# A change to a kernel

A Trainium2 kernel in raw Bass. Each change is traced through the code before it is run; then its result is given, and at the end why.

## The inputs

From the reference program:

~~~python
kernel_name = 'mk_conv_seq_d2_conv_nhwc64_f43b41'
~~~

The reference program's inputs, by name, type and shape:

~~~text
x: float32 [8, 64, 64, 64]
L0_conv_wf: float32 [64, 8]
L0_conv_bf: float32 [8]
L0_conv_wg: float32 [64, 8]
L0_conv_bg: float32 [8]
L0_conv_wh: float32 [64, 64]
L0_conv_bh: float32 [64]
L0_conv_gamma: float32 []
L1_conv_Wq: float32 [64, 64]
L1_conv_bq: float32 [64]
L1_conv_Wk: float32 [64, 64]
L1_conv_bk: float32 [64]
L1_conv_Wv: float32 [64, 64]
L1_conv_bv: float32 [64]
L1_conv_gamma: float32 [1]
~~~

## The kernel

This version passes the check below. Parts that the changes do not touch are left out, as marked.

~~~python
import math
from contextlib import ExitStack
import concourse.bass as bass
from concourse import mybir
F32 = mybir.dt.float32
F16 = mybir.dt.float16
BF16 = mybir.dt.bfloat16
I32 = mybir.dt.int32
ALU = mybir.AluOpType
ACT = mybir.ActivationFunctionType
AX_X = mybir.AxisListType.X
ds = bass.ds
P = 128
BANK = 512
# ... lines 15 to 18 left out
def attention_pair_kernel(nc, x, wf, bf, wg, bg, wh, bh, gamma0, wq, bq, wk, bk, wv, bv, gamma1, out):
    B, H, W, C = x.shape
    N = H * W
    CK = wf.shape[1]
    T = N // P
    C1 = C + 1
    NQ = N // BANK
    CH = 2 * BANK
    NCH = N // CH
    BPC = CH // P
    KS = 9 * CK
    KM = KS + 3
    MROW = 64
    GFW = 2 * CK
    PW = GFW + C
    VW = C + 1
    TR = BANK // P
    RND = T // TR
    RT = T // BPC
    ATN = N // BANK
# ... lines 39 to 41 left out
    RING = 4
# ... lines 43 to 46 left out
    LOW = [{"dve": [0, 1], "pool": [2, 3]}, {"pool": [0, 1, 2]}]
# ... lines 48 to 51 left out
    FREE = 1
    assert N % (P * BPC) == 0 and C == 64 and CK == 8 and NCH == 4
    x_t = x.rearrange("b h w c -> b (h w) c").rearrange("b (p t) c -> b p t c", p=P)
    out_t = out.rearrange("b h w c -> b (h w) c").rearrange("b (p t) c -> b p t c", p=P)
    with ExitStack() as ctx:
        def sb(name, shape, dt):
            return ctx.enter_context(nc.sbuf_tensor(name, shape, dt))
        def sem(name):
# ... lines 60 to 71 stand in the diff
        bound_in = sb("bound_in", [C1, 1], F32)
        gammas = sb("gammas", [P, 2], F32)
# ... lines 74 to 80 stand in the diff
        piece = [sb(f"piece{k}", [P, T, GFW], BF16) for k in range(3)]
        g_stack = sb("g_stack", [P, 2, T, KM + 1], BF16)
        f_stack = sb("f_stack", [P, T, KM + 1], BF16)
        g_tr = sb("g_tr", [KM, 2, N], BF16)
        f_tr = sb("f_tr", [KM, 2, N], BF16)
        tile_max = sb("tile_max", [P, BPC, ATN], F32)
        row_max0 = sb("row_max0", [P, BPC], F32)
        max_rest = sb("max_rest", [P, BPC], F32)
        inv_sum0 = sb("inv_sum0", [P, 2, BPC // 2], F32)
        inv_gam0 = sb("inv_gam0", [P, 2, BPC // 2], F32)
        att0 = sb("att0", [P, BPC, C], F32)
        probs = sb("probs", [P, RING, CH], F32)
        e_high = sb("e_high", [P, U1, CH], F16)
        e_whole = sb("e_whole", [P, U1 // 4, CH], F32)
        e_low = sb("e_low", [P, U1, CH], F16)
        h_high = sb("h_high", [P, 2, T, VW], F16)
        h_low = sb("h_low", [P, 2, T, C], F16)
# ... lines 98 to 102 left out
        v_up = sb("v_up", [P, 2], F32)
        gam_down0 = sb("gam_down0", [P, 2], F32)
        gam_down1 = sb("gam_down1", [P, 1], F32)
        q_split = sb("q_split", [P, N], F16)
        k_high = sb("k_high", [P, N], F16)
        k_low = sb("k_low", [P, N], F16)
        v1 = sb("v1", [P, T, C], F32)
        v_scaled = sb("v_scaled", [P, 2, NCH, C], F32)
        v_high = sb("v_high", [P, 2, NCH, C], F16)
        v_low = sb("v_low", [P, 2, NCH, C], F16)
# ... lines 113 to 122 left out
        row_max1 = sb("row_max1", [P, 2], F32)
        below_max = sb("below_max", [P, 2, NCH], F32)
        chunk_w = sb("chunk_w", [P, 2, NCH], F32)
        part_sum = sb("part_sum", [P, 2, NCH], F32)
        part_scr = sb("part_scr", [P, NCH], F32)
# ... lines 128 to 135 stand in the diff
        pj_ps, pj_act, pj_dve = sem("pj_ps"), sem("pj_act"), sem("pj_dve")
        piece_ready, g_stacked, f_stacked = sem("piece_ready"), sem("g_stacked"), sem("f_stacked")
        ft_ps, gt_ps, ft_sb, gt_sb = sem("ft_ps"), sem("gt_ps"), sem("ft_sb"), sem("gt_sb")
        a_ready, a_used = sem("a_ready"), sem("a_used")
        max_split, mrow_ps, mrow_sb = sem("max_split"), sem("mrow_ps"), sem("mrow_sb")
        st_ready, exp0_done, pv0_done = sem("st_ready"), sem("exp0_done"), sem("pv0_done")
        att0_ready, x_mid_ready = sem("att0_ready"), sem("x_mid_ready")
# ... lines 143 to 148 stand in the diff
        high_by = {"act": sem("high_by_act"), "pool": sem("high_by_pool")}
        low_by = {"dve": sem("low_by_dve"), "pool": sem("low_by_pool")}
        v_abs_ready, v_top_ready = ([sem(f"{n}_{layer}") for layer in range(2)] for n in ("v_abs_ready", "v_top_ready"))
        h_scale_ready = sem("h_scale_ready")
        h_scaled_ready, h_high_ready, h_low_ready = sem("h_scaled_ready"), sem("h_high_ready"), sem("h_low_ready")
# ... lines 154 to 160 stand in the diff
        def loads(image, early=False):
            return image + 1 if early else image * 2
        def half_of_blocks(r, odd):
            return x_tr[0:C, r * CH:(r + 1) * CH].rearrange("c (k a n) -> c k a n", a=2, n=P)[:, :, odd, :]
        def part_done(table, sems, layer, image, k4, u, wraps_back=0):
# ... lines 166 to 172 left out
        def wait_low(eng, layer, image, k4, u, ago=0):
            done, count = part_done(LOW, low_by, layer, image, k4, u, ago)
            eng.wait_ge(done, count + FREE_LOW)
        def split_high(copy, slot, u):
            return copy(e_high[:, slot, :], probs[:, u % RING, :])
        def split_low(subtract, slot, u):
# ... lines 179 to 221 stand in the diff
            nc.gpsimd.memset(ident[:], 0.0).then_inc(ident_zero, 1)
            pool.wait_ge(ident_zero, 1)
            nc.gpsimd.affine_select(out=ident[:], in_=ident[:], compare_op=ALU.not_equal, fill=1.0, base=0,
                                    pattern=[[-1, P]], channel_multiplier=1).then_inc(ident_f, 1)
# ... lines 226 to 229 left out
            nc.gpsimd.memset(proj[:, :, PW:PW + 1], 1.0).then_inc(const_ready, 1)
# ... lines 231 to 240 left out
            for n, (free, by) in enumerate(((y_ready, FREE), (att0_ready, FREE), (x_mid_ready, FREE), (y_stored, 16 * FREE),
                                               (h_low_ready, FREE))):
                nc.gpsimd.memset(credit[:, 8 + n:9 + n], 0.0).then_inc(free, by)
            nc.gpsimd.memset(zeros[:], 0.0).then_inc(const_ready, 1)
            nc.gpsimd.memset(h_high[:, :, :, C:VW], 1.0).then_inc(const_ready, 1)
            pool.wait_ge(const_ready, 10)
            def largest_value(image, layer):
                pool.wait_ge(v_abs_ready[layer], image + 1)
                pool.sem_inc(pool_go, 1)
                nc.gpsimd.partition_all_reduce(v_top[:, layer:layer + 1], v_abs[:, layer:layer + 1], P,
                                               bass.bass_isa.ReduceOp.max).then_inc(v_top_ready[layer], 1)
            def split(layer, image, k, k4, u, slot):
                high, low = u % 4 in HIGH[layer]["pool"], u % 4 in LOW[layer]["pool"]
                step = image * STEPS0 + k
                if high:
                    pool.wait_ge(*((exp0_done, step + 1 + FREE_ST) if layer == 0 else (exp1_done, step + 1 + FREE_S1)))
                    pool.wait_ge(pv0_done if layer == 0 else pv1_done, step + 1)
                    pool.sem_inc(pool_go, 1)
                    split_high(lambda o, i: nc.gpsimd.tensor_scalar(o, i, 1.0, 0.0, ALU.mult, ALU.add), slot, u
# ... lines 260 to 266 left out
            def stack_g(image, par):
                for k in range(3):
                    pool.wait_ge(piece_ready, image * 3 + k + 1)
                    dst = g_stack[:, par, :, 3 * CK * k:3 * CK * (k + 1)].rearrange("p t (r c) -> p t r c", r=3)
# ... lines 271 to 302 stand in the diff
        def _(pe):
            def transposes(image, layer, src):
                for r in range(RT):
                    if layer == 1:
                        pe.wait_ge(x_mid_ready, image * NCH + r + 1 + FREE)
                    for k in range(BPC // 2):
                        t = r * BPC + 2 * k
                        mm = nc.tensor.transpose(score_banks[:, r, k * P:(k + 1) * P],
                                                 src[:, t:t + 2, :].rearrange("p a c -> p (a c)"), ident[:, :])
# ... lines 312 to 318 stand in the diff
                for r in range(RND):
                    if r >= 4:
                        pe.wait_ge(pj_act if r % 2 == 0 else pj_dve, image * (RND // 2) + (r - 4) // 2 + 1)
                    for k in range(TR):
                        t = r * TR + k
                        mm = nc.tensor.matmul(score_banks[:, r % 4, k * P:k * P + PW], x_tr[:, t * P:(t + 1) * P],
                                              w0[:, :], start=True, stop=True)
# ... lines 326 to 333 stand in the diff
                            pe.wait_ge(stacked, (image + 1) * 3)
                        if r >= 2:
                            pe.wait_ge(used, image * NCH + r - 1)
                        bank = sum_banks[0:KM, 2 * (r % 2) + which, :].bitcast(BF16)
                        rows = KM if which == 0 else KS
                        for k in range(BPC):
                            t = r * BPC + k
                            blk = src[:, t, 0:rows] if which == 0 else src[:, par, t, 0:rows]
                            mm = nc.tensor.transpose(bank[0:rows, k * P:(k + 1) * P], blk, ident_b[:, :])
                        mm.then_inc(ready, 1)
            def max_pass_tile(image, par, blk, j):
                tile = image * ATS + blk * ATN + j
                pe.wait_ge(a_used, tile + 1)
                nc.tensor.matmul(sum_banks[:, 2 + j % 2, :], g_tr[0:KS, par, ds(blk * P, P)],
                                 f_tr[0:KS, par, j * BANK:(j + 1) * BANK], start=True, stop=True).then_inc(a_ready, 1)
            def max_rows(image, par, q):
                pe.wait_ge(max_split, image * NCH + q + 1)
                for k in range(BPC):
                    mm = nc.tensor.matmul(sum_banks[0:KM, 2 + k // 4, (k % 4) * P:(k % 4 + 1) * P],
                                          g_stack[:, par, q * BPC + k, 0:KM], ident_b[:, :], start=True, stop=True)
                mm.then_inc(mrow_ps, 1)
            def scores0(image, par, q, i, u):
                step = image * NCH * T + q * T + i
                pe.wait_ge(exp0_done, step + 1)
                for h in range(2):
                    mm = nc.tensor.matmul(score_banks[:, 2 * (u % 2) + h, :], f_tr[0:KM, par, ds(i * P, P)],
                                          g_tr[0:KM, par, ds(q * CH + h * BANK, BANK)], start=True, stop=True)
                mm.then_inc(st_ready, 1)
            def products(low_slot, bank_of, width, pitch, highs, lows):
                for n in range(BPC):
                    bank, o = bank_of(n)
                    for e in (e_high, e_low):
                        for v in (highs, lows):
                            mm = nc.tensor.matmul(sum_banks[:, bank, o:o + v.shape[-1]], e[:, low_slot, n * P:(n + 1) * P],
                                                  v, start=False, stop=True, skip_group_check=True)
# ... lines 369 to 375 stand in the diff
                products(u % U0, lambda n: (n // 4, (n % 4) * VW), VW, VW,
                         h_high[:, par, i, :], h_low[:, par, i, :]).then_inc(pv0_done, 1)
            def chunk0(image, par, q, ahead):
                pe.wait_ge(exp1_done, image * STEPS1 + FREE_S1)
                pe.wait_ge(mrow_sb, image * NCH + q + 1)
                def steps(t, first):
                    for u in range(U0):
                        i = t * U0 + u
                        scores0(image, par, q, i, u)
                        if first and u == 0:
                            pe.wait_ge(y_ready, image * NCH + FREE)
                        for j in range(2 * (u % 4), 2 * (u % 4) + 2):
                            max_pass_tile(*ahead[:2], ahead[2] * BPC + t * (U0 // 4) + u // 4, j)
                        if first and u == LAG0:
                            pe.wait_ge(att0_ready, image * NCH + q + FREE)
                            pe.wait_ge(h_low_ready, (image + 1) * NCH + FREE)
                            open_sums(2)
                        if not first or u >= LAG0:
# ... lines 394 to 397 left out
                for i in range(T - LAG0, T):
                    values0(image, par, q, i, q * (T // 4) + i // 4, i)
                    if i == T - LAG0 + 1:
                        max_rows(*ahead)
            def scores1(image, i, k, u):
                pe.wait_ge(exp1_done, image * STEPS1 + k + 1)
                for h in range(2):
                    col = (u % NCH) * CH + h * BANK
                    bank = score_banks[:, 2 * (u % 2) + h, :]
                    nc.tensor.matmul(bank, q_split[:, ds(i * P, P)], k_high[:, col:col + BANK], start=True, stop=False)
                    mm = nc.tensor.matmul(bank, q_split[:, ds(i * P, P)], k_low[:, col:col + BANK],
                                          start=False, stop=True)
                mm.then_inc(s_ready, 1)
            def values1(image, i, k4, u):
# ... lines 412 to 414 left out
                if j == WHOLE:
                    pe.wait_ge(exp1_done, image * STEPS1 + k4 * 4 + j + 1 + FREE_S1)
                    for n in range(BPC):
                        mm = nc.tensor.matmul(sum_banks[:, j, n * C:(n + 1) * C], e_whole[:, u // 4, n * P:(n + 1) * P],
# ... lines 419 to 427 left out
            pe.wait_ge(w_in, 16 * N_W)
# ... lines 429 to 433 left out
            with pe.Fori(0, BPC) as blk:
# ... lines 435 to 437 left out
            with pe.Fori(0, B) as image:
# ... lines 439 to 446 left out
                for r in range(NCH):
                    for k in range(BPC):
                        t = r * BPC + k
                        mm = nc.tensor.matmul(score_banks[:, r, k * C:(k + 1) * C], x_tr[:, t * P:(t + 1) * P],
                                              w1v[:, :], start=True, stop=True)
                    mm.then_inc(v1_ps, 1)
                pe.wait_ge(bound_sent, image + 1)
# ... lines 454 to 474 stand in the diff
                            pe.wait_ge(gt_sb, (image + 3) * NCH)
                            open_sums(NCH)
                        if not first or u >= LAG1:
                            v = u - LAG1
# ... lines 479 to 485 left out
        def _(act):
            def transposed(image, layer):
                for r in range(RT):
                    act.wait_ge(xt_ps[layer], image * RT + r + 1)
                    nc.scalar.copy(half_of_blocks(r, 0), score_banks[0:C, r, :].rearrange("c (k n) -> c k n", n=P)
                                   ).then_inc(xt_act[layer], 1)
            def max_rows(image, par, q):
                act.wait_ge(mrow_ps, image * NCH + q + 1)
                nc.scalar.copy(g_tr[MROW:KM, par, ds(q * CH, CH)].rearrange("p (a n) -> p a n", a=2),
                               sum_banks[MROW:KM, 2:4, :]).then_inc(mrow_sb, 1)
            def chunk0(image, q, ahead):
                with act.Fori(0, T // U0) as t:
                    for u in range(U0):
# ... lines 499 to 502 left out
                        nc.scalar.activation(probs[:, u % RING, :].rearrange("p (a n) -> p a n", a=2),
                                             score_banks[:, 2 * (u % 2):2 * (u % 2) + 2, :],
                                             ACT.Exp, bias=log_up[:, 0:1]).then_inc(exp0_done, 1)
                        if u % 4 in HIGH[0]["act"]:
                            act.wait_ge(exp0_done, step + 1 + FREE_ST)
                            act.wait_ge(pv0_done, step + 1)
                            split_high(nc.scalar.copy, u, u).then_inc(high_by["act"], 1)
                max_rows(*ahead)
            def project0(image):
                transposed(image, 0)
                for r in range(0, RND, 2):
                    act.wait_ge(pj_ps, image * RND + r + 1)
                    nc.scalar.copy(proj[:, r * TR:(r + 1) * TR, 0:PW],
                                   score_banks[:, r % 4, :].rearrange("p (k n) -> p k n", k=TR)[:, :, 0:PW]
                                   ).then_inc(pj_act, 1)
            def stack_f(image):
                for k in range(3):
                    act.wait_ge(piece_ready, image * 3 + k + 1)
# ... lines 521 to 547 stand in the diff
                with act.Fori(0, NCH - 1) as q:
                    chunk0(image, q, (image, par, q + 1))
                chunk0(image, NCH - 1, (image + 1, next_par, 0))
                project0(image + 2)
                transposed(image, 1)
                stack_f(image + 2)
                for r in range(NCH):
# ... lines 555 to 566 stand in the diff
                        k4 = t * 2 + u // 4
                        act.wait_ge(bias_ready, step + 1)
                        if u % 4 == WHOLE:
                            act.wait_ge(pv1_done, step + 1)
                            dst = e_whole[:, u // 4, :]
                        else:
                            wait_low(act, 1, image, k4, u, ago=1)
                            dst = probs[:, u % RING, :]
                        nc.scalar.activation(dst.rearrange("p (a n) -> p a n", a=2),
                                             score_banks[:, 2 * (u % 2):2 * (u % 2) + 2, :],
                                             ACT.Exp, bias=exp_bias[:, u:u + 1], scale=down[:, 0:1],
                                             accum_out=part_sum[:, u // NCH, u % NCH:u % NCH + 1]
                                             ).then_inc(exp1_done, 1)
                        if u % 4 in HIGH[1]["act"]:
                            act.wait_ge(exp1_done, step + 1 + FREE_S1)
                            act.wait_ge(pv1_done, step + 1)
                            split_high(nc.scalar.copy, u, u).then_inc(high_by["act"], 1)
# ... lines 584 to 589 left out
        def _(dve):
            class Chain:
                base, n = 0, 0
                def link(self, ins):
                    ins.then_inc(dve_step, 1)
                    self.n += 1
                    dve.wait_ge(dve_step, self.base + self.n)
            chain = Chain()
# ... lines 598 to 604 stand in the diff
            LINK_BOUND, LINK_CHUNK, LINK_BELOW, LINK_W = 13, 1, 1, 5
            LINK_BLOCK = NCH * LINK_CHUNK + LINK_BELOW + LINK_W
            L0 = NCH * (LINK_MAX + LINK_ATT)
            BETWEEN = LINK_PIECES + LINK_BOUND
            PER_IMAGE = L0 + BETWEEN + T * LINK_BLOCK
            def transposed(image, layer):
                for r in range(RT):
                    dve.wait_ge(xt_ps[layer], image * RT + r + 1)
                    nc.vector.tensor_copy(half_of_blocks(r, 1), score_banks[C:P, r, :]
                                          .rearrange("c (k n) -> c k n", n=P)).then_inc(xt_dve[layer], 1)
            def block_max(image, blk, slot, js):
                for j in js:
                    dve.wait_ge(a_ready, image * ATS + blk * ATN + j + 1)
                    nc.vector.reduce_max(tile_max[:, slot, j:j + 1], sum_banks[:, 2 + j % 2, :], AX_X
                                         ).then_inc(a_used, 1)
            def steps0(image, q, ahead):
                with dve.Fori(0, T // U0) as t:
                    for u in range(U0):
                        slot = t * (U0 // 4) + u // 4
                        block_max(ahead[0], ahead[2] * BPC + slot, slot, range(2 * (u % 4), 2 * (u % 4) + 2))
# ... lines 625 to 629 left out
            def image_scale(image, layer, extra, gam_down):
                col = slice(layer, layer + 1)
                dve.wait_ge(v_top_ready[layer], image + 1)
                chain.link(nc.vector.tensor_scalar(v_top1[:, col], v_top[:, col], 2.0 ** -100, None, ALU.max))
                chain.link(nc.vector.tensor_scalar(v_pow2[:, col].bitcast(I32), v_top1[:, col].bitcast(I32),
                                                   EXPONENT_BITS, None, ALU.bitwise_and))
                chain.link(nc.vector.reciprocal(v_inv[:, col], v_pow2[:, col]))
                chain.link(nc.vector.tensor_scalar(gam_down, v_pow2[:, col], gammas[:, col],
                                                   2.0 ** (extra - HALF_TOP), ALU.mult, ALU.mult))
                up_ = nc.vector.tensor_scalar(v_up[:, col], v_inv[:, col], 2.0 ** (HALF_TOP - extra), None, ALU.mult)
                if layer == 0:
                    up_.then_inc(h_scale_ready, 1)
                else:
                    chain.link(up_)
            def split_max(image, par, q):
                dve.wait_ge(a_used, image * ATS + (q + 1) * BPC * ATN + FREE_A)
                blocks = ds(q * BPC, BPC)
                chain.link(nc.vector.reduce_max(row_max0[:, :], tile_max[:, :, :], AX_X))
                chain.link(nc.vector.tensor_scalar(g_stack[:, par, blocks, KS], row_max0[:, :], -1.0, None, ALU.mult))
                chain.link(nc.vector.scalar_tensor_tensor(max_rest[:, :], row_max0[:, :], -1.0,
                                                          g_stack[:, par, blocks, KS], ALU.mult, ALU.subtract))
                chain.link(nc.vector.tensor_copy(g_stack[:, par, blocks, KS + 1], max_rest[:, :]))
                nc.vector.tensor_tensor(g_stack[:, par, blocks, KS + 2], max_rest[:, :], g_stack[:, par, blocks, KS + 1],
                                        ALU.subtract).then_inc(max_split, 1)
            def attention0(image, par, q):
                dve.wait_ge(pv0_done, image * NCH * T + (q + 1) * T + FREE_E0)
                dve.wait_ge(x_mid_ready, image * NCH + q + FREE)
                sums = sum_banks[:, 0:2, 0:4 * VW].rearrange("p a (k c) -> p a k c", c=VW)
                chain.link(nc.vector.reciprocal(inv_sum0[:, :, :], sums[:, :, :, C]))
                chain.link(nc.vector.tensor_scalar(inv_gam0[:, :, :], inv_sum0[:, :, :], gam_down0[:, ds(par, 1)], None, ALU.mult))
                nc.vector.tensor_tensor(att0[:, :, :].rearrange("p (a k) c -> p a k c", a=2), sums[:, :, :, 0:C],
                                        inv_gam0[:, :, :].unsqueeze(3).to_broadcast([P, 2, BPC // 2, C]),
                                        ALU.mult).then_inc(att0_ready, 1)
            def rebase(value):
                chain.base, chain.n = value, 0
            def project0(image):
                transposed(image, 0)
                for r in range(1, RND, 2):
                    dve.wait_ge(pj_ps, image * RND + r + 1)
                    nc.vector.tensor_copy(proj[:, r * TR:(r + 1) * TR, 0:PW],
                                          score_banks[:, r % 4, :].rearrange("p (k n) -> p k n", k=TR)[:, :, 0:PW]
                                          ).then_inc(pj_dve, 1)
            def pieces(image):
                dve.wait_ge(pj_dve, (image + 1) * (RND // 2))
                dve.wait_ge(pj_act, (image + 1) * (RND // 2))
                src = proj[:, :, 0:GFW]
                for k in range(3):
                    nc.vector.tensor_copy(piece[k][:, :, :], src).then_inc(piece_ready, 1)
                    if k < 2:
                        dve.wait_ge(piece_ready, image * 3 + k + 1)
                        chain.link(nc.vector.tensor_tensor(src, src, piece[k][:, :, :], ALU.subtract))
# ... lines 681 to 688 stand in the diff
            dve.wait_ge(const_ready, 10)
            with dve.Fori(0, 2) as image:
                rebase(image * LINK_PIECES + START)
                project0(image)
                pieces(image)
                largest_h()
                transposed_g(image, image % 2)
                image_scale(image, 0, 0, gam_down0[:, ds(image, 1)])
                assert chain.n == LINK_PIECES
            rebase(START + 2 * LINK_PIECES)
            with dve.Fori(0, BPC) as blk:
# ... lines 700 to 702 left out
            with dve.Fori(0, B) as image:
                start = image * PER_IMAGE + START
                par, next_par = image % 2, (image + 1) % 2
                with dve.Fori(0, NCH - 1) as q:
# ... lines 707 to 710 left out
                    assert chain.n == LINK_MAX + LINK_ATT
# ... lines 712 to 714 left out
                attention0(image, par, NCH - 1)
                rebase(start + L0)
                project0(image + 2)
                pieces(image + 2)
                transposed(image, 1)
# ... lines 720 to 725 stand in the diff
                                                   None, ALU.bitwise_and))
                chain.link(nc.vector.reciprocal(inv_pow2[:, :], pow2[:, :]))
                chain.link(nc.vector.tensor_scalar(up[:, :], inv_pow2[:, :], 2.0 ** HALF_TOP, None, ALU.mult))
                chain.link(nc.vector.tensor_scalar(down1[:, :], pow2[:, :], 2.0 ** -HALF_TOP, None, ALU.mult))
                chain.link(nc.vector.tensor_tensor(down[:, :], down1[:, :], down1[:, :], ALU.mult))
# ... lines 731 to 751 stand in the diff
                    dve.wait_ge(chunk_w_ready, image * T + i + 1)
                    dve.wait_ge(exp1_done, image * STEPS1 + (i + 1) * NCH + FREE_S1)
                    chain.link(nc.vector.tensor_tensor_reduce(
                        out=part_scr[:, :], in0=part_sum[:, par, :], in1=chunk_w[:, par, :], scale=1.0, scalar=0.0,
                        op0=ALU.mult, op1=ALU.add, accum_out=row_sum1[:, par:par + 1]))
                    chain.link(nc.vector.reciprocal(inv_sum1[:, par:par + 1], row_sum1[:, par:par + 1]))
                    chain.link(nc.vector.tensor_scalar(norm_w[:, par, :], chunk_w[:, par, :], inv_sum1[:, par:par + 1],
                                                       v_up[:, 1:2], ALU.mult, ALU.mult))
                def weigh_values(i, par):
                    dve.wait_ge(pv1_done, image * NCH * T + i * NCH + FREE_E1 - NCH)
                    chain.link(nc.vector.tensor_tensor(v_scaled[:, par, :, :],
                                                       v1[:, i, :].unsqueeze(1).to_broadcast([P, NCH, C]),
                                                       norm_w[:, par, :].unsqueeze(2).to_broadcast([P, NCH, C]), ALU.mult))
                def split_values(par):
                    chain.link(nc.vector.tensor_copy(v_high[:, par, :, :], v_scaled[:, par, :, :]))
                    nc.vector.tensor_tensor(v_low[:, par, :, :], v_scaled[:, par, :, :], v_high[:, par, :, :],
                                            ALU.subtract).then_inc(v_split_ready, 1)
                def steps1(t, first):
                    for u in range(U1):
# ... lines 771 to 773 left out
                        chain.link(nc.vector.reduce_max(chunk_max[:, par, j:j + 1],
                                                        score_banks[:, 2 * (u % 2):2 * (u % 2) + 2, :]
                                                        .rearrange("p a n -> p (a n)"), AX_X))
                        nc.vector.tensor_scalar(exp_bias[:, u:u + 1], chunk_max[:, par, j:j + 1], neg_down[:, 0:1],
                                                LOG_UP, ALU.mult, ALU.add).then_inc(bias_ready, 1)
                        if j == NCH - 1:
                            chain.link(nc.vector.reduce_max(row_max1[:, par:par + 1], chunk_max[:, par, :], AX_X))
                            nc.vector.tensor_scalar(below_max[:, par, :], chunk_max[:, par, :],
                                                    row_max1[:, par:par + 1], down[:, 0:1], ALU.subtract, ALU.mult
                                                    ).then_inc(below_ready, 1)
                        if not (first and par == 0):
# ... lines 785 to 793 left out
                with dve.Fori(1, T // 2) as t:
                    rebase(main + t * (2 * LINK_BLOCK) - LINK_W)
                    steps1(t, False)
                    assert chain.n == 2 * LINK_BLOCK
# ... lines 798 to 802 left out
                for j in range(NCH):
                    blocks = slice(j * BPC, (j + 1) * BPC)
                    nc.vector.scalar_tensor_tensor(
                        out=x_mid[:, blocks, :].rearrange("p k c -> p (k c)"), in0=sum_banks[:, j, :],
                        scalar=gam_down1[:, :], in1=x_mid[:, blocks, :].rearrange("p k c -> p (k c)"),
                        op0=ALU.mult, op1=ALU.add).then_inc(y_ready, 1)
# ... lines 809 to 826 left out
~~~

## The check

Each version is built for the chip and then run in the instruction-level simulator with its race detector on. The run must end, and the outputs must be finite and agree with the reference within bounds. A version can fail by a data race, a semaphore race, a deadlock, NaN or inf, wrong values, a read of memory that it has not written, or a refusal by the build. The simulator fills memory that was never written with NaN and refuses most reads of bytes that still belong to an earlier tile.

## Change 1, to the kernel above

~~~diff
--- before.py
+++ after.py
@@ -60,12 +60,12 @@
             return ctx.enter_context(nc.semaphore(name))
         score_banks = ctx.enter_context(nc.psum_tensor("score_banks", [P, 4, BANK], F32))
         sum_banks = ctx.enter_context(nc.psum_tensor("sum_banks", [P, 4, BANK], F32))
-        x_in = sb("x_in", [P, T, C], F32)
+        x_in = sb("x_in", [P, T + BPC, C], F32)
         x_mid = sb("x_mid", [P, T, C], F32)
         x_tr = sb("x_tr", [C1, N], F32)
         w0 = sb("w0", [C1, PW], F32)
-        w1 = sb("w1", [C1, 4, C], F32)
-        w1s = sb("w1s", [C1, 4 * C], F32)
+        w1 = sb("w1", [C1, 2, C], F32)
+        w1s = sb("w1s", [C1, 2 * C], F32)
         w1v = sb("w1v", [C1, C], F32)
         w_row = sb("w_row", [C1, 1], F32)
         x_abs = sb("x_abs", [C1, 1], F32)
@@ -74,7 +74,7 @@
         ident = sb("ident", [P, P], F32)
         ident_b = sb("ident_b", [P, P], BF16)
         ones = sb("ones", [C1, 1], F32)
-        zeros = sb("zeros", [P, BANK], F16)
+        zeros = sb("zeros", [P, P], F16)
         ones_b = sb("ones_b", [P, 1], BF16)
         credit = sb("credit", [P, 13], F32)
         proj = sb("proj", [P, T, PW + 1], F32)
@@ -128,8 +128,7 @@
         row_sum1 = sb("row_sum1", [P, 2], F32)
         inv_sum1 = sb("inv_sum1", [P, 2], F32)
         norm_w = sb("norm_w", [P, 2, NCH], F32)
-        w_in, y_stored = sem("w_in"), sem("y_stored")
-        x_loaded, x_last_loaded = sem("x_loaded"), sem("x_last_loaded")
+        w_in, x_loaded, y_stored = sem("w_in"), sem("x_loaded"), sem("y_stored")
         ident_zero, ident_f, ident_ready, const_ready = sem("ident_zero"), sem("ident_f"), sem("ident_ready"), sem("const_ready")
         w_ready = sem("w_ready")
         xt_ps, xt_act, xt_dve = ([sem(f"{n}_{layer}") for layer in range(2)] for n in ("xt_ps", "xt_act", "xt_dve"))
@@ -143,6 +142,7 @@
         bound_sent, bound_ps, w1s_ready = sem("bound_sent"), sem("bound_ps"), sem("w1s_ready")
         v1_ps, v1_sb = sem("v1_ps"), sem("v1_sb")
         qk_ps, high_done, low_done = sem("qk_ps"), sem("high_done"), sem("low_done")
+        k_copied = [sem(f"k_copied_{j}") for j in range(NCH)]
         s_ready, bias_ready, exp1_done, pv1_done = sem("s_ready"), sem("bias_ready"), sem("exp1_done"), sem("pv1_done")
         below_ready, chunk_w_ready, y_ready = sem("below_ready"), sem("chunk_w_ready"), sem("y_ready")
         dve_step = sem("dve_step")
@@ -154,7 +154,7 @@
         v_split_ready = sem("v_split_ready")
         pool_go = sem("pool_go")
         block = ctx.enter_context(nc.Block())
-        N_W = 18
+        N_W = 14
         def wait_x_tr(eng, image, layer):
             eng.wait_ge(xt_act[layer], (image + 1) * RT)
             eng.wait_ge(xt_dve[layer], (image + 1) * RT)
@@ -179,43 +179,41 @@
             return subtract(e_low[:, slot, :], probs[:, u % RING, :], e_high[:, slot, :], ALU.subtract)
         @block.sync
         def _(sp):
-            LAST = T - BPC
-            def load(image):
-                sp.dma_start(x_in[:, 0:LAST, :], x_t[image, :, 0:LAST, :]).then_inc(x_loaded, 16)
-                sp.dma_start(x_in[:, LAST:T, :], x_t[image, :, LAST:T, :]).then_inc(x_last_loaded, 16)
+            def load(image, first_block):
+                sp.dma_start(x_in[:, first_block:first_block + T, :], x_t[image]).then_inc(x_loaded, 16)
             for col, w_, b_ in ((0, wg, bg), (CK, wf, bf), (GFW, wh, bh)):
                 n = w_.shape[1]
                 sp.dma_start(w0[0:C, col:col + n], w_).then_inc(w_in, 16)
                 sp.dma_start(w0[C:C1, col:col + n], b_.unsqueeze(0)).then_inc(w_in, 16)
-            load(0)
-            for k, w_, b_ in ((0, wq, bq), (1, wq, bq), (2, wk, bk), (3, wk, bk)):
+            load(0, 0)
+            for k, w_, b_ in ((0, wq, bq), (1, wk, bk)):
                 sp.dma_start(w1[0:C, k, :], w_).then_inc(w_in, 16)
-                if k % 2 == 0:
-                    continue
-                sp.dma_start(w1[C:C1, k - 1, :], b_.unsqueeze(0)).then_inc(w_in, 16)
                 sp.dma_start(w1[C:C1, k, :], b_.unsqueeze(0)).then_inc(w_in, 16)
             sp.dma_start(w1v[0:C, :], wv).then_inc(w_in, 16)
             sp.dma_start(w1v[C:C1, :], bv.unsqueeze(0)).then_inc(w_in, 16)
             sp.dma_start(gammas[:, 0:1], gamma0.partition_broadcast(P)).then_inc(w_in, 16)
             sp.dma_start(gammas[:, 1:2], gamma1.partition_broadcast(P)).then_inc(w_in, 16)
             sp.wait_ge(xt_ps[0], RT)
-            load(1 % B)
+            load(1 % B, 0)
             sp.wait_ge(xt_ps[0], 2 * RT)
-            load(0)
+            load(0, BPC)
             with sp.Fori(0, B) as image:
-                ahead = (image + 2) % B
+                ahead, following = (image + 2) % B, (image + 1) % B
                 sp.wait_ge(x_mid_ready, image * NCH + NCH - 1 + FREE)
-                sp.dma_start(x_in[:, 0:LAST, :], x_t[ahead, :, 0:LAST, :]).then_inc(x_loaded, 16)
+                load(ahead, 0)
+                sp.wait_ge(xt_ps[0], (image + 3) * RT)
                 sp.wait_ge(x_mid_ready, image * NCH + NCH + FREE)
-                sp.dma_start(x_in[:, LAST:T, :], x_t[ahead, :, LAST:T, :]).then_inc(x_last_loaded, 16)
-                sp.wait_ge(xt_ps[0], (image + 3) * RT)
-                load((image + 1) % B)
+                load(following, BPC)
+                for j in range(NCH):
+                    cols = slice(j * CH, (j + 1) * CH)
+                    for part, done in ((k_high, high_done), (k_low, low_done)):
+                        sp.wait_ge(done, 2 * (image * NQ + (j + 1) * (CH // BANK)))
+                        sp.dma_start(part[0:C, cols], part[C:P, cols]).then_inc(k_copied[j], 16)
                 for j in range(NCH):
                     sp.wait_ge(y_ready, image * NCH + j + 1 + FREE)
                     sp.dma_start(out_t[image, :, j * BPC:(j + 1) * BPC, :],
                                  x_mid[:, j * BPC:(j + 1) * BPC, :]).then_inc(y_stored, 16)
             sp.wait_ge(x_loaded, (3 + 2 * B) * 16)
-            sp.wait_ge(x_last_loaded, (3 + 2 * B) * 16)
             sp.wait_ge(y_stored, 16 * (NCH * B + FREE))
         @block.gpsimd
         def _(pool):
@@ -271,32 +269,32 @@
                     src = piece[k][:, :, 0:CK].unsqueeze(2).to_broadcast([P, T, 3, CK])
                     one = ones_b[:, :].unsqueeze(2).unsqueeze(3).to_broadcast([P, T, 3, CK])
                     nc.gpsimd.tensor_tensor(dst, src, one, ALU.mult).then_inc(g_stacked, 1)
-            def low_values(image, par):
-                for r in range(NCH):
-                    blocks = slice(r * BPC, (r + 1) * BPC)
-                    pool.wait_ge(h_high_ready, image * NCH + r + 1)
-                    nc.gpsimd.tensor_tensor(h_low[:, par, blocks, :], proj[:, blocks, GFW:PW],
-                                            h_high[:, par, blocks, 0:C], ALU.subtract).then_inc(h_low_ready, 1)
+            def low_values(image, par, r):
+                blocks = slice(r * BPC, (r + 1) * BPC)
+                pool.wait_ge(h_high_ready, image * NCH + r + 1)
+                nc.gpsimd.tensor_tensor(h_low[:, par, blocks, :], proj[:, blocks, GFW:PW],
+                                        h_high[:, par, blocks, 0:C], ALU.subtract).then_inc(h_low_ready, 1)
             with pool.Fori(0, 2) as image:
                 stack_g(image, image % 2)
                 largest_value(image, 0)
-                low_values(image, image % 2)
+                for r in range(NCH):
+                    low_values(image, image % 2, r)
             with pool.Fori(0, B) as image:
                 with pool.Fori(0, NCH) as q:
                     with pool.Fori(0, T // U0) as t:
                         for u in range(U0):
                             split(0, image, q * T + t * U0 + u, q * (T // 4) + t * (U0 // 4) + u // 4, u, u)
                     pool.wait_ge(x_loaded, 16 * (2 * image + 3))
-                    pool.wait_ge(x_last_loaded, 16 * (2 * image + 3))
                     pool.wait_ge(y_stored, (image * NCH + FREE) * 16)
                     pool.wait_ge(att0_ready, image * NCH + q + 1 + FREE)
                     nc.gpsimd.tensor_tensor(x_mid[:, ds(q * BPC, BPC), :], att0[:, :, :],
-                                            x_in[:, ds(q * BPC, BPC), :], ALU.add).then_inc(x_mid_ready, 1)
+                                            x_in[:, ds(q * BPC + BPC, BPC), :], ALU.add).then_inc(x_mid_ready, 1)
                 par = image % 2
                 stack_g(image + 2, par)
                 largest_value(image + 2, 0)
                 largest_value(image, 1)
-                low_values(image + 2, par)
+                for r in range(NCH):
+                    low_values(image + 2, par, r)
                 with pool.Fori(0, T // 2) as t:
                     steps1(image, t)
         @block.tensor
@@ -312,7 +310,6 @@
                     mm.then_inc(xt_ps[layer], 1)
             def project0(image, early):
                 pe.wait_ge(x_loaded, 16 * loads(image, early))
-                pe.wait_ge(x_last_loaded, 16 * loads(image, early))
                 transposes(image, 0, x_in)
                 wait_x_tr(pe, image, 0)
                 pe.wait_ge(h_low_ready, image * NCH + FREE)
@@ -326,8 +323,8 @@
                     mm.then_inc(pj_ps, 1)
                 pe.wait_ge(pj_act, (image + 1) * (RND // 2))
                 pe.wait_ge(pj_dve, (image + 1) * (RND // 2))
-            def transpose_stacks(image, par):
-                for r in range(NCH):
+            def transpose_stacks(image, par, rounds=range(NCH)):
+                for r in rounds:
                     for src, stacked, used, ready, which in ((f_stack, f_stacked, ft_sb, ft_ps, 0),
                                                              (g_stack, g_stacked, gt_sb, gt_ps, 1)):
                         if r == 0:
@@ -369,7 +366,8 @@
                 return mm
             def open_sums(banks):
                 for j in range(banks):
-                    nc.tensor.matmul(sum_banks[:, j, :], zeros[:, 0:P], zeros[:, :], start=True, stop=True,
+                    nc.tensor.matmul(sum_banks[:, j, :], zeros[:, :],
+                                     zeros[:, :].unsqueeze(1).to_broadcast([P, BANK // P, P]), start=True, stop=True,
                                      skip_group_check=True)
             def values0(image, par, q, i, k4, u):
                 wait_low(pe, 0, image, k4, u)
@@ -454,21 +452,22 @@
                 nc.tensor.matmul(sum_banks[:, 0, 0:1], bound_in[:, :].to_broadcast([C1, P]), ones[:, :],
                                  start=True, stop=True).then_inc(bound_ps, 1)
                 pe.wait_ge(w1s_ready, image + 1)
-                for c in range(2 * NQ):
+                pe.wait_ge(mrow_sb, (image + 1) * NCH + 1)
+                pe.wait_ge(att0_ready, (image + 1) * NCH + FREE)
+                for c in range(NQ):
                     if c < 4:
                         pe.wait_ge(v1_sb, image * NCH + c + 1)
                     else:
-                        pe.wait_ge(low_done, image * 2 * NQ + c - 3)
-                    side = 1 - c % 2
-                    nc.tensor.matmul(score_banks[:, c % 4, :], w1s[:, side * 2 * C:(side + 1) * 2 * C],
-                                     x_tr[:, (c // 2) * BANK:(c // 2 + 1) * BANK],
+                        pe.wait_ge(low_done, 2 * (image * NQ + c - 3))
+                    nc.tensor.matmul(score_banks[:, c % 4, :], w1s[:, :], x_tr[:, c * BANK:(c + 1) * BANK],
                                      start=True, stop=True).then_inc(qk_ps, 1)
-                pe.wait_ge(mrow_sb, (image + 1) * NCH + 1)
-                pe.wait_ge(att0_ready, (image + 1) * NCH + FREE)
-                transpose_stacks(image + 2, par)
-                pe.wait_ge(low_done, (image + 1) * 2 * NQ)
+                    if c % 2 == 1:
+                        transpose_stacks(image + 2, par, [c // 2])
+                pe.wait_ge(low_done, 2 * (image + 1) * NQ)
                 def steps1(t, first):
                     for u in range(U1):
+                        if first and u < NCH:
+                            pe.wait_ge(k_copied[u], 32 * (image + 1))
                         scores1(image, t * 2 + u // NCH, t * U1 + u, u)
                         if first and u == LAG1:
                             pe.wait_ge(ft_sb, (image + 3) * NCH)
@@ -521,27 +520,29 @@
                     dst = f_stack[:, :, 0:KS].rearrange("p t (r k c) -> p t r k c", r=3, k=3)[:, :, :, k, :]
                     src = piece[k][:, :, CK:GFW].unsqueeze(2).to_broadcast([P, T, 3, CK])
                     nc.scalar.copy(dst, src).then_inc(f_stacked, 1)
-            def transposed_f(image, par):
-                for r in range(NCH):
+            def transposed_f(image, par, rounds=range(NCH)):
+                for r in rounds:
                     act.wait_ge(ft_ps, image * NCH + r + 1)
                     nc.scalar.copy(f_tr[0:KM, par, r * CH:(r + 1) * CH],
                                    sum_banks[0:KM, 2 * (r % 2), :].bitcast(BF16)).then_inc(ft_sb, 1)
-            def high_values(image, par):
-                for r in range(NCH):
-                    blocks = slice(r * BPC, (r + 1) * BPC)
-                    act.wait_ge(h_scale_ready, image + 1)
-                    nc.scalar.activation(proj[:, blocks, GFW:PW], proj[:, blocks, GFW:PW], ACT.Copy,
-                                         scale=v_up[:, 0:1]).then_inc(h_scaled_ready, 1)
-                for r in range(NCH):
-                    blocks = slice(r * BPC, (r + 1) * BPC)
-                    act.wait_ge(h_scaled_ready, image * NCH + r + 1)
-                    nc.scalar.copy(h_high[:, par, blocks, 0:C], proj[:, blocks, GFW:PW]).then_inc(h_high_ready, 1)
+            def scale_values(image, r):
+                blocks = slice(r * BPC, (r + 1) * BPC)
+                act.wait_ge(h_scale_ready, image + 1)
+                nc.scalar.activation(proj[:, blocks, GFW:PW], proj[:, blocks, GFW:PW], ACT.Copy,
+                                     scale=v_up[:, 0:1]).then_inc(h_scaled_ready, 1)
+            def high_values(image, par, r):
+                blocks = slice(r * BPC, (r + 1) * BPC)
+                act.wait_ge(h_scaled_ready, image * NCH + r + 1)
+                nc.scalar.copy(h_high[:, par, blocks, 0:C], proj[:, blocks, GFW:PW]).then_inc(h_high_ready, 1)
             act.wait_ge(const_ready, 10)
             with act.Fori(0, 2) as image:
                 project0(image)
                 stack_f(image)
                 transposed_f(image, image % 2)
-                high_values(image, image % 2)
+                for r in range(NCH):
+                    scale_values(image, r)
+                for r in range(NCH):
+                    high_values(image, image % 2, r)
             max_rows(0, 0, 0)
             with act.Fori(0, B) as image:
                 par, next_par = image % 2, (image + 1) % 2
@@ -555,12 +556,16 @@
                     act.wait_ge(v1_ps, image * NCH + r + 1)
                     nc.scalar.copy(v1[:, r * BPC:(r + 1) * BPC, :],
                                    score_banks[:, r, :].rearrange("p (k c) -> p k c", k=BPC)).then_inc(v1_sb, 1)
-                for c in range(2 * NQ):
-                    act.wait_ge(qk_ps, image * 2 * NQ + c + 1)
-                    dst = (k_high if c % 2 == 0 else q_split)[:, (c // 2) * BANK:(c // 2 + 1) * BANK]
-                    nc.scalar.copy(dst, score_banks[:, c % 4, :]).then_inc(high_done, 1)
-                transposed_f(image + 2, par)
-                high_values(image + 2, par)
+                for c in range(NQ):
+                    act.wait_ge(qk_ps, image * NQ + c + 1)
+                    for dst, rows in ((q_split, slice(0, C)), (k_high, slice(C, P))):
+                        nc.scalar.copy(dst[rows, c * BANK:(c + 1) * BANK], score_banks[rows, c % 4, :]
+                                       ).then_inc(high_done, 1)
+                    if c % 2 == 0:
+                        scale_values(image + 2, c // 2)
+                    else:
+                        transposed_f(image + 2, par, [c // 2])
+                        high_values(image + 2, par, c // 2)
                 with act.Fori(0, T // 2) as t:
                     for u in range(U1):
                         step = image * STEPS1 + t * U1 + u
@@ -598,7 +603,7 @@
             nc.vector.memset(x_tr[C:C1, :], 1.0).then_inc(const_ready, 1)
             nc.vector.memset(x_abs[C:C1, :], 1.0).then_inc(const_ready, 1)
             dve.wait_ge(w_in, 16 * N_W)
-            chain.link(nc.vector.tensor_reduce(w_row[:, :], w1[:, 0:4:2, :], mybir.AxisListType.XY, ALU.add,
+            chain.link(nc.vector.tensor_reduce(w_row[:, :], w1[:, :, :], mybir.AxisListType.XY, ALU.add,
                                                apply_absolute_value=True))
             START = chain.n
             LINK_PIECES, LINK_MAX, LINK_ATT = 6, 4, 2
@@ -681,8 +686,8 @@
             def largest_h():
                 nc.vector.tensor_reduce(v_abs[:, 0:1], proj[:, :, GFW:PW], mybir.AxisListType.XY, ALU.max,
                                         apply_absolute_value=True).then_inc(v_abs_ready[0], 1)
-            def transposed_g(image, par):
-                for r in range(NCH):
+            def transposed_g(image, par, rounds=range(NCH)):
+                for r in rounds:
                     dve.wait_ge(gt_ps, image * NCH + r + 1)
                     nc.vector.tensor_copy(g_tr[0:KS, par, r * CH:(r + 1) * CH],
                                           sum_banks[0:KS, 2 * (r % 2) + 1, :].bitcast(BF16)).then_inc(gt_sb, 1)
@@ -720,6 +725,8 @@
                 wait_x_tr(dve, image, 1)
                 chain.link(nc.vector.tensor_reduce(x_abs[0:C, :], x_tr[0:C, :], AX_X, ALU.max, apply_absolute_value=True))
                 nc.vector.tensor_tensor(bound_in[:, :], x_abs[:, :], w_row[:, :], ALU.mult).then_inc(bound_sent, 1)
+                largest_h()
+                image_scale(image + 2, 0, 0, gam_down0[:, ds(par, 1)])
                 dve.wait_ge(bound_ps, image + 1)
                 chain.link(nc.vector.tensor_scalar(bound[:, :], sum_banks[:, 0, 0:1], 2.0 ** -100, None, ALU.max))
                 chain.link(nc.vector.tensor_scalar(pow2[:, :].bitcast(I32), bound[:, :].bitcast(I32), EXPONENT_BITS,
@@ -731,21 +738,18 @@
                 chain.link(nc.vector.tensor_scalar(neg_down[:, :], down[:, :], -1.0, None, ALU.mult))
                 nc.vector.tensor_scalar(w1s[:, :], w1[:, :, :].rearrange("p a c -> p (a c)"), up[0:C1, 0:1], None,
                                         ALU.mult).then_inc(w1s_ready, 1)
-                largest_h()
-                for c in range(2 * NQ):
-                    dve.wait_ge(high_done, image * 2 * NQ + c + 1)
-                    cols = slice((c // 2) * BANK, (c // 2 + 1) * BANK)
-                    if c % 2 == 0:
-                        nc.vector.tensor_tensor(k_low[:, cols], score_banks[:, c % 4, :], k_high[:, cols],
-                                                ALU.subtract).then_inc(low_done, 1)
-                    else:
-                        nc.vector.tensor_tensor(q_split[C:P, cols], score_banks[C:P, c % 4, :], q_split[C:P, cols],
-                                                ALU.subtract).then_inc(low_done, 1)
                 dve.wait_ge(v1_sb, (image + 1) * NCH)
                 nc.vector.tensor_reduce(v_abs[:, 1:2], v1[:, :, :], mybir.AxisListType.XY, ALU.max,
                                         apply_absolute_value=True).then_inc(v_abs_ready[1], 1)
-                transposed_g(image + 2, par)
-                image_scale(image + 2, 0, 0, gam_down0[:, ds(par, 1)])
+                for c in range(NQ):
+                    dve.wait_ge(high_done, 2 * (image * NQ + c + 1))
+                    cols = slice(c * BANK, (c + 1) * BANK)
+                    nc.vector.tensor_tensor(q_split[C:P, cols], score_banks[0:C, c % 4, :], q_split[0:C, cols],
+                                            ALU.subtract).then_inc(low_done, 1)
+                    nc.vector.tensor_tensor(k_low[C:P, cols], score_banks[C:P, c % 4, :], k_high[C:P, cols],
+                                            ALU.subtract).then_inc(low_done, 1)
+                    if c % 2 == 1:
+                        transposed_g(image + 2, par, [c // 2])
                 image_scale(image, 1, -EXP_UP, gam_down1[:, :])
                 assert chain.n == BETWEEN
                 def weigh_chunks(i, par):
~~~

### Trace

1. The hunks in order.
- Buffers: `x_in` grows to T+BPC blocks; `w1` and `w1s` are halved; `zeros` becomes [P, P].
- Semaphores: `x_last_loaded` goes, four `k_copied[j]` arrive, `N_W` goes 18 to 14.
- SP: `load(image, first_block)` places an image at block 0 or BPC. New DMAs copy `k_high`/`k_low` rows C:P to rows 0:C.
- Pool: `low_values` per r; the residual is read at `q*BPC + BPC`.
- PE: one wait removed; `transpose_stacks` by rounds; `open_sums` moving operand broadcast; NQ projections instead of 2·NQ, with transposes between; a wait on `k_copied[u]`.
- ACT: `scale_values` and `high_values` split and interleaved; two half-partition copies per c.
- DVE: `w_row` over all of `w1`; `largest_h` and layer-0 `image_scale` earlier; the low parts rewritten.

2. Sizes. The assert gives NCH=4, so N=4096, T=32, BPC=8, CH=1024, NQ=8, RT=4. SBUF change per partition: x_in +2048, w1 −512, w1s −512, zeros −768, net +256 bytes. Growth is small, and some buffers are left out.

3. Weight count. Six for w0, 2·2 for w1, two for w1v and two gammas give 14, equal to `N_W`. `w_row` formerly summed copies 0 and 2, one q and one k; it now sums both slots, giving the same value. Both `w1` slots receive rows 0:C and C:C1 before the wait on 14·16.

4. Can a load overwrite `x_in` blocks still being read? In image 0, pool reads blocks 8–15, 16–23, 24–31, then 32–39. `load(ahead, 0)` writes 0–31 after `x_mid_ready` reaches 3+FREE, so three readers are done and the last reads only 32–39. The layer-0 transposes read 0–31. `load(following, BPC)` writes 8–39 after `xt_ps[0]` reaches (image+3)·4 and after the fourth x_mid. Neither reader remains.

5. Does one `x_loaded` mix two loads in flight? Loads 1, 2, 3 go out before the loop, with `xt_ps` waits between them, and those transposes waited for each full count. In the loop, load 2·image+4 is what `loads(image+2)` = 2·image+4 expects. SP waits for the transposes that consumed it before issuing 2·image+5. Pool's 2·image+3 is 3 at image 0, which is `load(0, BPC)`; at image 1 it is 5, the following image. SP's next load waits for x_mid from pool, which waited on that count. The Trainium skill's DMA page warns that a shared semaphore with two DMAs in flight may fill early; here none overlap. The final count is 3+2B, which matches.

6. Is the new arithmetic right? `w1s` columns 0–63 are q and 64–127 are k, so each score bank holds q in rows 0–63 and k in rows 64–127. ACT copies q to `q_split[0:C]` and k to `k_high[C:P]`. DVE writes q minus q_high into `q_split[C:P]` and k minus k_high into `k_low[C:P]`. The DMAs mirror k into rows 0–63. `scores1` then contracts [q_high; q_low] with [k_high; k_high] and [k_low; k_low], as before.

7. Operand legality. The q subtraction takes PSUM rows 0–63 and SBUF rows 0–63 and writes rows 64–127. A shift of 64 already occurs in `transposed`, from `score_banks[C:P]` to `x_tr[0:C]`. Each has one PSUM and one SBUF tensor input, so neither the two-PSUM rule nor the quadrant hang rule applies. The broadcast zeros supply 4·128 = 512 columns for one 2 KiB bank, and pool writes all of `zeros`.

8. Are the copied k rows ordered? `high_done` gains 2 per c, so chunk j asks for 2·(image·8+2(j+1)): 4 for j=0 and 16 for j=3 at image 0, exactly the two c's of that chunk. `low_done` counts likewise. Two DMAs add 32 to `k_copied[j]`, and PE waits for 32·(image+1), the full sum, before `scores1` with u=j reads column j·CH. Rows C:P are covered by `low_done` ≥ 16. In the next image, ACT overwrites rows C:P only after `qk_ps`, which PE issues after that `k_copied` wait. SP's mirror write follows `high_done`, itself after the new matmuls; the Trainium skill's TensorE page says matmuls complete in program order, so old score reads are finished.

9. Score banks. c=0..3 waits v1_sb c+1. c=4 waits `low_done` 2·(image·8+1), c=7 waits 2·(image·8+4): both DVE reads of bank c−4 are done. DVE starts c only after both ACT halves, through 2·(image·8+c+1). No two engines meet on a bank.

10. Sum banks and a possible cycle. `mrow_sb` and `att0_ready` now precede the c loop and depend on earlier ACT and DVE work. `w1s_ready` proves that bank 0's bound was read. Round 0 follows c=1, round 1 c=3. At c=5, round 2 needs `ft_sb` and `gt_sb` of round 0. ACT runs `transposed_f` [0] after its c=1 copies; DVE runs `transposed_g` [0] after low parts of c=1. Both need only PE round 0, already issued. Round 3 repeats this after c=7. No cycle here.

11. Does `scale_values` at c=0 wait on something behind it? It needs `h_scale_ready`, set by DVE's `image_scale(image + 2, 0)`, now before `bound_ps`. That needs pool's `largest_value(image + 2, 0)`, fed by `largest_h` just above and by stacking that depends on pieces made earlier. Pool needs nothing later from DVE, so it advances. `largest_h` reads `proj` before ACT scales it, through the same chain.

12. Chain totals. Pieces 2, layer-0 scale 4, x_abs plus seven bound links 8, layer-1 scale 5: 19 = 6+13. The assert holds. `gam_down0[:, par]` is rewritten after `attention0` on DVE, whose reading link was waited for.

13. `high_values` r waits h_scaled_ready image·4+r+1, matched by scale r at c=2r. It writes `h_high[:, par]` after `qk_ps`, later than PE's last `values0` of that parity. `low_values` counts are unchanged, 4 per image. SP blocks on `high_done` before the stores, and nothing before `y_ready` needs a store of this image.

14. No fault has appeared. The riskiest new access is the mirror of k rows 0–63, closed by `pe.wait_ge(k_copied[u], 32 * (image + 1))`. Left-out lines are the residual doubt, along with acceptance of the broadcast moving operand. The forecast is that it passes.

Verdict before the run: it passes the check (chance of passing: 85 in 100).

### Result

The version passed the check.

## Why change 1 passed

A near version failed with a data race:

~~~text
RaceCondition: Serialization hazard (Pool instruction with Q7 core 4 reading SBUF partitions 64-79 then Pool instruction with Q7 core 0 reading SBUF partitions 64-79): the earlier instruction is Pool instruction #156 and engine Pool is only synchronized with Pool instructions through #155 when the current instruction issues; two Q7 cores both reading, or both writing, the same 16 SBUF partitions at the same time can corrupt data and hang the Pool engine (seen on trn2 hardware). Make the Pool engine wait for the earlier instruction's completion before it issues the current one.
Earlier instruction:
[cut]
~~~

From that version to this one (the hunks that bear on the fault; 2 others are left out):

~~~diff
--- before.py
+++ after.py
@@ -198,9 +199,15 @@
             load(0, BPC)
             with sp.Fori(0, B) as image:
+                ahead, following = (image + 2) % B, (image + 1) % B
                 sp.wait_ge(x_mid_ready, image * NCH + NCH - 1 + FREE)
-                load((image + 2) % B, 0)
+                load(ahead, 0)
                 sp.wait_ge(xt_ps[0], (image + 3) * RT)
                 sp.wait_ge(x_mid_ready, image * NCH + NCH + FREE)
-                load((image + 1) % B, BPC)
+                load(following, BPC)
+                for j in range(NCH):
+                    cols = slice(j * CH, (j + 1) * CH)
+                    for part, done in ((k_high, high_done), (k_low, low_done)):
+                        sp.wait_ge(done, 2 * (image * NQ + (j + 1) * (CH // BANK)))
+                        sp.dma_start(part[0:C, cols], part[C:P, cols]).then_inc(k_copied[j], 16)
                 for j in range(NCH):
                     sp.wait_ge(y_ready, image * NCH + j + 1 + FREE)
@@ -287,13 +294,6 @@
                 largest_value(image + 2, 0)
                 largest_value(image, 1)
-                for c in range(NQ):
-                    for part, done in ((k_high, high_done), (k_low, low_done)):
-                        pool.wait_ge(done, 2 * (image * NQ + c + 1))
-                        pool.sem_inc(pool_go, 1)
-                        cols = slice(c * BANK, (c + 1) * BANK)
-                        nc.gpsimd.tensor_scalar(part[0:C, cols], part[C:P, cols], 1.0, 0.0, ALU.mult, ALU.add
-                                                ).then_inc(k_copied, 1)
-                    if c % 2 == 1:
-                        low_values(image + 2, par, c // 2)
+                for r in range(NCH):
+                    low_values(image + 2, par, r)
                 with pool.Fori(0, T // 2) as t:
                     steps1(image, t)
~~~

The weak place is the duplication of k rows 64–127 into rows 0–63, which the single projection now requires. It holds because SP issues it as a DMA: `sp.dma_start(part[0:C, cols], part[C:P, cols]).then_inc(k_copied[j], 16)`, after `high_done` and `low_done` cover both c of the chunk.

In the near version Pool made this copy with `nc.gpsimd.tensor_scalar(part[0:C, cols], part[C:P, cols], ...)`. The rule comes from the message together with the settled core count: cores count from the operand's start partition, and two Q7 cores must not read the same 16 partitions at once. An operand starting at 0 puts core 4 on partitions 64–79; `part[C:P]` starts at 64 and puts core 0 there. The waits on `high_done` and `low_done` track ACT and DVE, so nothing made Pool wait for its own #156.

The part of the message shown names no source line for #156; its description of the earlier instruction is cut. It is likely a start-0 Pool instruction just ahead of a copy: `low_values` after an odd c, or the reduction in `largest_value` ahead of the first copy. With the copy on SP, no Pool instruction in the printed diff reads from partition 64, so that overlap cannot arise there.

On a chip. No chip run of this version is shown, and a pass in the simulator leaves that open.

The trace in hindsight. The forecast was right. Step 8 decided it: 2·(image·8+2(j+1)) gives 4 and 16 at image 0, two DMAs of 16 make the 32 per image in `k_copied[j]`, and rows C:P are covered by `low_done`. Recounting the SBUF net of 256 bytes, the 14 weight loads, the load counts 2·image+3 to 2·image+5 and the 19 chain links confirms each. The trace chose the copy as the riskiest access, though on ordering grounds; it did not consider Pool's core mapping, which the printed SP copy avoids. The pass settles for the checker the two doubts of step 14: the broadcast moving operand of `open_sums` and the left-out lines. Step 2 rested partly on left-out buffers.

To carry over. When a partition-shifting copy is placed on Pool or moved off it, count each operand's Q7 cores from its start partition and check that Pool waits for its own earlier instruction wherever two cores would read the same 16 partitions. If a DMA replaces it, check that the consumer waits for the full sum of the copies on that semaphore.
